# A change to a kernel

A Trainium2 kernel in raw Bass. Each change is traced through the code before it is run; then its result is given, and at the end why.

## The inputs

From the reference program:

~~~python
kernel_name = 'mk_xattn_ffn_d2_seqx_r4_9eacf6'
~~~

The reference program's inputs, by name, type and shape:

~~~text
x: float32 [8, 100, 256]
ctx_768: float32 [8, 361, 192]
mask_BxS2_bf1: bool [8, 361]
L0_xattn_Wq: float32 [256, 256]
L0_xattn_bq: float32 [256]
L0_xattn_Wk: float32 [192, 256]
L0_xattn_bk: float32 [256]
L0_xattn_Wv: float32 [192, 256]
L0_xattn_bv: float32 [256]
L0_xattn_Wo: float32 [256, 256]
L0_xattn_bo: float32 [256]
L0_ffn_Wg: float32 [256, 8]
L0_ffn_bg: float32 [8]
L0_ffn_W1: float32 [8, 256, 1024]
L0_ffn_b1: float32 [8, 1024]
L0_ffn_W2: float32 [8, 1024, 256]
L0_ffn_b2: float32 [8, 256]
L1_xattn_g_norm: float32 [256]
L1_xattn_Wq: float32 [256, 512]
L1_xattn_Wkv: float32 [192, 1024]
L1_xattn_null_kv: float32 [2, 64]
L1_xattn_q_scale: float32 [64]
L1_xattn_k_scale: float32 [64]
L1_xattn_Wo: float32 [512, 256]
L1_xattn_g_out: float32 [256]
L1_ffn_router_w: float32 [64, 256]
L1_ffn_e_bias: float32 [64]
L1_ffn_Wg: float32 [64, 256, 128]
L1_ffn_Wu: float32 [64, 256, 128]
L1_ffn_Wd: float32 [64, 128, 256]
L1_ffn_SWg: float32 [256, 256]
L1_ffn_SWu: float32 [256, 256]
L1_ffn_SWd: float32 [256, 256]
~~~

## The kernel

This version passes the check below. Parts that the changes do not touch are left out, as marked.

~~~python
import numpy as np
import concourse.bass as bass
from concourse import mybir
F32 = mybir.dt.float32
F32R = mybir.dt.float32r
I32 = mybir.dt.int32
U32 = mybir.dt.uint32
U8 = mybir.dt.uint8
ACT = mybir.ActivationFunctionType
ALU = mybir.AluOpType
AX = mybir.AxisListType
P = 128
# ... lines 13 to 18 stand in the diff
SCALE0 = 16 ** -0.5
LOOK = 3
AHEAD = 2
NPB = 4
SLOT_V = 3 * 512
def build(nc, a):
    sb = nc.alloc_sbuf_tensor
    sem = nc.alloc_semaphore
    psum = nc.alloc_psum_tensor("psum", [P, 8, 512], F32)
    x = sb("x", [NQ, B + 1, D], F32)
    ident = sb("ident", [P, P], F32)
# ... lines 30 to 36 left out
    kT_all = sb("kT_all", [P, 4 * (B + 1) * (NKV + 1)], F32)
    vals_at = nc.sbuf_base
    v_all = sb("v_all", [P, B, 3, 512], F32)
    qT_all = sb("qT_all", [P, 4 * (B + 1) * NQ], F32)
    q0_all = qT_all[:, 0:4 * B * NQ].rearrange("p (r c n) -> p r c n", r=2, c=2)
    qm_at = nc.sbuf_base
    qm = [sb(f"qm{p}", [P, 16, NQ], F32) for p in range(2)]
    vs = [sb(f"vs{p}", [P, 3, 512], F32) for p in range(2)]
    probs_at = nc.sbuf_base
    probs = sb("probs", [NQ, NPB, 2, NKV + 1], F32)
    negmax = sb("negmax", [NQ, NPB, 2], F32)
    sums = sb("sums", [NQ, 2, 16], F32)
    inv_sums = sb("inv_sums", [NQ, 16], F32)
    probsT = [sb("probsT0", [P, 3, 2 * NQ], F32)]
    probsT1_at = nc.sbuf_base
    probsT.append(sb("probsT1", [P, 3, 2 * NQ], F32))
# ... lines 53 to 59 stand in the diff
        "q (c n) -> q c n", c=2)]
    CTX0 = B + 1
    xn = sb("xn", [NQ, D], F32)
    xnT = sb("xnT", [P, 2, NQ], F32)
    headmask = sb("headmask", [P, 8], F32)
    parity = sb("parity", [P, 2], F32)
    bo0_rows = vs[0][0:NQ, 0, 0:D]
    probsT0 = [probsT[0], probsT[1], vs[1][:, :, 0:2 * NQ], vs[1][:, :, 256:256 + 2 * NQ]]
    row_top = sb("row_top", [NQ, NPB, 2], F32)
    early = sb("early", [P, (B + 1) * D], F32)
    wq0, wk0, wv0, wo0 = (early[:, k * 2 * D:(k + 1) * 2 * D].rearrange("p (c n) -> p c n", c=2) for k in range(4))
    wk0 = wk0[0:DCC]
    wv0 = wv0[0:DCC + 1]
# ... lines 73 to 81 left out
    vals_arena = v_all[:, :, :, :].rearrange("p b t n -> p (b t n)")
    def carve(arena, at, shape):
        n = int(np.prod(shape))
        view = arena[:, at[0]:at[0] + n]
        at[0] += n
        names = " ".join("abc"[:len(shape)])
        return view.rearrange(f"p ({names}) -> p {names}", **{k: v for k, v in zip("abc", shape)})
    def carve_r(name, base, at, shape):
        n = int(np.prod(shape))
        view = nc.alloc_sbuf_tensor_at(name, [P, n], F32R, offset=base + 4 * at[0])[:, :]
        at[0] += n
# ... lines 93 to 95 left out
    w1_e = [carve(vals_arena, at_v, (2, H0)) for _ in range(2)]
    w2_e = [carve(vals_arena, at_v, (HC, D)) for _ in range(2)]
# ... lines 98 to 118 left out
    route_b = sb("route_b", [P, B, E0], F32)
    counts = sb("counts", [P, B, E0], F32)
    per_expert = sb("per_expert", [P, 4, E0], F32)
    per_expert_i = sb("per_expert_i", [P, 3, E0], I32)
    block_starts = sb("block_starts", [P, MAXB], F32)
    slot_f = sb("slot_f", [NQ, B], F32)
    slot = sb("slot", [NQ, B], U32)
    zeros = sb("zeros", [P, D], F32)
    xs_dram = nc.dram_tensor("xs_dram", [(NBLK + 2) * P, D], F32, kind="Internal").ap()
    ys_dram = nc.dram_tensor("ys_dram", [NBLK * P, D], F32, kind="Internal").ap()
    HD1, SCALE1 = 64, 8.0
# ... lines 130 to 147 stand in the diff
    mask_bias = [flat(ctx_nat[p])[0:NQ, 0:NKV + 1] for p in range(2)]
    wo1 = sb("wo1", [P, 4, D], F32)
    g_norm = sb("g_norm", [NQ, D], F32)
    g_out = sb("g_out", [NQ, D], F32)
    turn = sb("turn", [NQ, NPB], F32)
    pool_turn = sb("pool_turn", [1, 1], F32)
    flt_max = sb("flt_max", [NQ, 1], F32)
    mask_u8 = sb("mask_u8", [NQ, B + 1, NKV], U8)
    null_row = sb("null_row", [P, HD1], F32)
    null_col = sb("null_col", [P, 1], F32)
    null_ss = sb("null_ss", [P, 1], F32)
# ... lines 159 to 185 left out
    stage_arena = nc.alloc_sbuf_tensor_at("stage_arena", [P, 3136], F32, offset=qm_at)[:, :]
# ... lines 187 to 193 left out
    we = [carve(vals_arena, at_v, (WALL,)) for _ in range(2)]
    we_high = [carve_r(f"we_high{p}", vals_at, at_v, (WALL,)) for p in range(2)]
    we_low = [carve_r(f"we_low{p}", vals_at, at_v, (WALL,)) for p in range(2)]
    h1T = carve(vals_arena, at_v, (B * NQ,))
    h1_high = [carve_r(f"h1_high{p}", vals_at, at_v, (B * NQ,)) for p in range(2)]
    group2 = vals_arena[0:NQ, at_v[0]:at_v[0] + 4 * B * G1 * 4].rearrange("q (k n) -> q k n", k=4)
    h1_low = [carve_r(f"h1_low{p}", vals_at, at_v, (B * NQ,)) for p in range(2)]
    coef = carve(vals_arena, at_v, (B, E1))[0:NQ]
    work2 = carve(vals_arena, at_v, (B, E1))[0:NQ]
    iota64 = sb("iota64", [E1, E1], F32)
    e_col = sb("e_col", [E1, 1], F32)
    group_sum = carve(vals_arena, at_v, (B, G1))[0:NQ]
    group_kept = carve(vals_arena, at_v, (B, G1))[0:NQ]
    top8 = carve(vals_arena, at_v, (B, 8))[0:NQ]
    weight_sum = sb("weight_sum", [NQ, B], F32)
    taken = carve(vals_arena, at_v, (E1,))[0:NQ]
    used = sb("used", [E1, 4], F32)
    place = carve(vals_arena, at_v, (E1,))[0:E1]
# ... lines 212 to 221 left out
    ctx_loaded = [sem(f"ctx_loaded{p}") for p in range(2)]
    ctxT_in_psum, ctxT_ready = sem("ctxT_in_psum"), sem("ctxT_ready")
# ... lines 224 to 237 left out
    xs_loaded, ys_in_psum, ys_stored = sem("xs_loaded"), sem("ys_in_psum"), sem("ys_stored")
# ... lines 239 to 245 left out
    w1x_high, w1x_split = sem("w1x_high"), sem("w1x_split")
    ctxT_split = sem("ctxT_split")
    const1_loaded = sem("const1_loaded")
    w1x_loaded = sem("w1x_loaded")
    null_v_stored = sem("null_v_stored")
# ... lines 251 to 254 left out
    v1_in_psum = sem("v1_in_psum")
# ... lines 256 to 269 left out
    k1_in_psum = sem("k1_in_psum")
# ... lines 271 to 302 left out
    class Attn0:
        def __init__(s):
            s.kT = kT_all[:, 0:2 * B * NKV].rearrange("p (c n) -> p c n", c=2)
# ... lines 306 to 322 left out
    NK1 = NKV + 1
    class Attn1:
        def __init__(s):
# ... lines 326 to 330 left out
            s.transposed = sem("L1_transposed")
            s.probsT_ready = sem("L1_probsT_ready")
            s.attended = sem("L1_attended")
            s.out_taken = sem("L1_out_taken")
            s.tok_ready = sem("L1_tok_ready")
            s.inv_ready = sem("L1_inv_ready")
            s.normalised = sem("L1_normalised")
            s.tokT_in_psum = sem("L1_tokT_in_psum")
            s.tokT_ready = sem("L1_tokT_ready")
            s.projected = sem("L1_projected")
            s.added = sem("L1_added")
# ... lines 342 to 347 stand in the diff
    q_ps = psum[:, 7, 0:2 * NQ].rearrange("p (c n) -> p c n", c=2)
    xnT1_ps = psum[:, 7, 0:2 * NQ].rearrange("p (c n) -> p c n", c=2)
    k1_ps = psum[:, 2:5, :]
    v1_ps = [psum[:, k, :] for k in (5, 6, 5)]
    q1_ps = psum[:, 7, :]
    score_ps = [psum[:, 2 * k:2 * k + 2, :] for k in range(2)]
    pT_ps = psum[:, 4:6, :].rearrange("p a (t n) -> p (a t) n", t=2)[:, 0:3, 0:2 * NQ]
    o_ps = psum[:, 6, 0:4 * NQ].rearrange("p (g n) -> p g n", g=4)
    y_ps = psum[:, 7, :]
    rows = [P, P, TAIL]
    rows1 = [P, P, TAIL + 1]
    def sp_load0(sp):
        sp.dma_start(x[:, 1:B + 1, :], a["x"].rearrange("b q d -> q b d")).then_inc(x_loaded, 16)
        sp_ctx(sp, 0, 0)
        for dst, src in (
            (wk0[:, :, :], a["L0_xattn_Wk"].rearrange("(c p) n -> p c n", p=DCC)),
            (wv0[0:DCC, :, :], a["L0_xattn_Wv"].rearrange("(c p) n -> p c n", p=DCC)),
            (wv0[DCC:DCC + 1, 1, :], a["L0_xattn_bv"].rearrange("(o n) -> o n", o=1)),
            (bk0[:, :], a["L0_xattn_bk"].rearrange("(c p) -> p c", p=P)),
            (wq0[:, :, :], a["L0_xattn_Wq"].rearrange("(c p) n -> p c n", p=P)),
            (bq0[:, :], a["L0_xattn_bq"].rearrange("(c p) -> p c", p=P)),
        ):
            sp.dma_start(dst, src, allow_slow_non_contiguous=True).then_inc(w0_loaded, 16)
        sp_ctx(sp, 1, 1)
        for dst, src in (
            (wo0[:, :, :], a["L0_xattn_Wo"].rearrange("(c p) n -> p c n", p=P)),
            (bo0_rows, a["L0_xattn_bo"].rearrange("(o n) -> o n", o=1).broadcast_to([NQ, D])),
        ):
# ... lines 376 to 384 stand in the diff
                sp.wait_ge(ctxT_in_psum, 2 * i + p - 1)
                sp_ctx(sp, 2 * i + p, p)
        sp.wait_ge(ctxT_in_psum, B - 1)
        sp.sem_inc(ctx_loaded[0], 32)
    def pool_consts(pool):
        nc.gpsimd.memset(ident[:, :], 0.0).then_inc(consts_ready, 1)
        nc.gpsimd.memset(headmask[:, :], 1.0).then_inc(consts_ready, 1)
        nc.gpsimd.memset(eps_col[:, :], EPS).then_inc(consts_ready, 1)
        nc.gpsimd.memset(ones_row[:, :], 1.0).then_inc(consts_ready, 1)
        pool.wait_ge(consts_ready, 4)
        for p in range(2):
            nc.gpsimd.memset(ctxT0[p][DCC:DCC + 1], 1.0).then_inc(consts_ready, 1)
            pool.wait_ge(consts_ready, 5 + p)
        nc.gpsimd.affine_select(out=ident[:, :], in_=ident[:, :], compare_op=ALU.not_equal, fill=1.0, base=0,
# ... lines 399 to 430 left out
    def dve_project0(dve):
# ... lines 432 to 439 left out
        with dve.Fori(0, B) as b:
# ... lines 441 to 445 left out
            nc.vector.tensor_copy(
                v_all[:, b, 0:FULL, :].rearrange("p t (h e) -> p (t h) e", e=32)[:, :, 0:16],
                v_ps[:, 0:FULL, :].rearrange("p t (h e) -> p (t h) e", e=16)).then_inc(v_stored, 1)
            nc.vector.tensor_copy(
                v_all[0:TAIL, b, FULL, :].rearrange("p (h e) -> p h e", e=32)[:, :, 0:16],
                v_ps[0:TAIL, FULL, :].rearrange("p (h e) -> p h e", e=16)).then_inc(v_stored, 1)
    def pe_project0(pe):
        pe.wait_ge(consts_ready, N_FIRST)
        def transpose_ctx(p, loaded):
            pe.wait_ge(ctx_loaded[p], loaded)
            for c in range(2):
                for t in range(3):
                    last = nc.tensor.transpose(ctxT_ps[:, c, t * P:t * P + rows[t]],
                                               ctx_nat[p][0:rows[t], t, c * DCC:(c + 1) * DCC],
                                               ident[0:rows[t], 0:rows[t]])
# ... lines 461 to 463 left out
        with pe.Fori(0, B // 2) as i:
            for p in range(2):
                b = 2 * i + p
                pe.wait_ge(ctxT_ready, b + 1)
                for m in range(2):
                    for c in range(2):
                        last = nc.tensor.matmul(k_ps[:, m, :], wk0[:, c, m * P:(m + 1) * P], ctxT0[p][0:DCC, c, :],
# ... lines 471 to 473 left out
                for c in range(2):
                    last = nc.tensor.transpose(xnT_ps[:, c, :], xn[:, c * P:(c + 1) * P], ident[0:NQ, 0:NQ])
# ... lines 476 to 478 left out
                for t in range(3):
                    for c in range(2):
                        last = nc.tensor.matmul(v_ps[0:rows[t], t, :], ctxT0[p][0:DCC + c, c, t * P:t * P + rows[t]],
                                                wv0[0:DCC + c, c, :], start=(c == 0), stop=(c == 1))
# ... lines 483 to 489 left out
    def act_project0(act):
# ... lines 491 to 496 left out
        def take_ctx(n, p):
            act.wait_ge(ctxT_in_psum, n + 1)
            nc.scalar.activation(ctxT0[p][0:DCC], ctxT_ps, ACT.Copy).then_inc(ctxT_ready, 1)
        take_ctx(0, 0)
        with act.Fori(0, B // 2) as i:
            for p in range(2):
                b = 2 * i + p
                act.wait_ge(k_in_psum, b + 1)
                for m in range(2):
                    nc.scalar.activation(A0.kT[:, m, bass.ds(b * NKV, NKV)], k_ps[:, m, :], ACT.Identity,
# ... lines 507 to 525 left out
    def pe_attend0(pe):
        def scores(m):
# ... lines 528 to 530 left out
            for strip, r in heads:
                at = slice(32 * strip, 32 * strip + 32)
                last = nc.tensor.matmul(psum[0:NQ, strip, 0:NKV], q0_all[at, r, c, b * NQ:(b + 1) * NQ],
                                        A0.kT[at, c, b * NKV:(b + 1) * NKV], start=True, stop=True)
            last.then_inc(A0.scores_ready, 1)
        def transposes(n):
# ... lines 537 to 539 left out
            for t in range(3):
                for hh in range(2):
                    last = nc.tensor.transpose(pT_ps[0:rows[t], t, hh * NQ:(hh + 1) * NQ],
                                               probs[:, n % NPB, hh, t * P:t * P + rows[t]], ident[0:NQ, 0:NQ])
            last.then_inc(A0.transposed, 1)
        def weighted(m):
# ... lines 546 to 549 left out
            for t in range(3):
                for strip, r in heads:
                    h = head0(c, strip, r)
                    at = 32 * (h % 4)
                    last = nc.tensor.matmul(o_ps[at:at + 32, h // 4, :], v_all[0:rows[t], b, t, 32 * h:32 * h + 32],
                                            probsT0[(2 * m + strip // 2) % 4][0:rows[t], t,
# ... lines 556 to 559 left out
        def finish_transpose(b):
            pe.wait_ge(A0.out_taken, b + 1)
            for g in range(4):
                last = nc.tensor.transpose(y_ps[0:NQ, g * P:(g + 1) * P], oT[:, g, :], ident[:, :])
            last.then_inc(A0.tok_ready, 1)
        def finish_transpose_back(b):
            pe.wait_ge(A0.normalised, b + 1)
            for c in range(2):
                last = nc.tensor.transpose(y_ps[:, c * NQ:(c + 1) * NQ], o_tok[:, c * P:(c + 1) * P],
                                           ident[0:NQ, 0:NQ])
# ... lines 570 to 591 left out
    def act_attend0(act):
        def exps(n):
            act.wait_ge(A0.clamped, 2 * n + 2)
            for hh in range(2):
                row = probs[:, n % NPB, hh, 0:NKV]
                last = nc.scalar.activation(row, row, ACT.Exp, bias=negmax[:, n % NPB, hh:hh + 1])
            last.then_inc(A0.exp_done, 1)
        def take(n):
            act.wait_ge(A0.transposed, n + 1)
            nc.scalar.activation(probsT0[n % 4][:, 0:FULL, :], pT_ps[:, 0:FULL, :], ACT.Copy).then_inc(A0.probsT_ready, 1)
        def take_tail(n):
            nc.scalar.activation(probsT0[n % 4][0:TAIL, FULL, :], pT_ps[0:TAIL, FULL, :], ACT.Copy
                                 ).then_inc(A0.probsT_ready, 1)
        def finish_take(b):
            act.wait_ge(A0.attended, b + 1)
            nc.scalar.activation(oT[:, :, :], o_ps, ACT.Copy).then_inc(A0.out_taken, 1)
        def finish_takeT(b):
            act.wait_ge(A0.tokT_in_psum, b + 1)
            nc.scalar.activation(o_tokT[:, 0:2, :], y_ps[:, 0:2 * NQ].rearrange("p (c n) -> p c n", c=2), ACT.Copy
# ... lines 611 to 629 left out
    def pool_attend0(pool):
        for n in range(2 * M0):
# ... lines 632 to 634 left out
            pair = probs[:, n % NPB, :, 0:NKV]
            nc.gpsimd.tensor_scalar(pair, pair, CLAMP, -CLAMP, ALU.min, ALU.max).then_inc(A0.clamped, 1)
    def dve_attend0(dve):
        def clip(n):
# ... lines 639 to 641 left out
            for hh in range(2):
                last = nc.vector.tensor_scalar(probs[:, n % NPB, hh, 0:NKV], psum[0:NQ, n % 2 * 2 + hh, 0:NKV], -CLAMP, None,
                                               ALU.max, ALU.max, accum_out=row_top[:, n % NPB, hh:hh + 1])
            last.then_inc(A0.clipped, 1)
        def take_tail(n):
            dve.wait_ge(A0.transposed, n + 1)
            nc.vector.tensor_copy(probsT0[n % 4][0:TAIL, FULL, :], pT_ps[0:TAIL, FULL, :]).then_inc(A0.probsT_ready, 1)
# ... lines 649 to 678 left out
    xnT_all_ps = [psum[:, k, 0:4 * NQ].rearrange("p (b c n) -> p b c n", b=2, c=2) for k in range(4)]
    logits_ps = psum[0:NQ, 4, 0:B * E0].rearrange("p (b e) -> p b e", b=B)
    ranks_ps = psum[0:NQ, 5, 0:B * E0].rearrange("p (b e) -> p b e", b=B)
    totals_ps = psum[:, 6, 0:B * E0].rearrange("p (b e) -> p b e", b=B)
    xsT_ps = psum[:, 0, 0:2 * P].rearrange("p (c n) -> p c n", c=2)
    b1_ps = psum[:, 1, 0:E0 * HC]
    hid_ps = [psum[:, 2 + k, :].rearrange("p (m n) -> p m n", m=4) for k in range(2)]
    ys_ps = psum[:, 6, 0:D]
# ... lines 687 to 765 left out
        before = route_a[:, :].rearrange("p (b e k) -> p b e k", b=B, e=E0)
# ... lines 767 to 776 left out
    def act_gate(act):
        act.wait_ge(ln_stats, 2 * B)
        nc.scalar.activation(std[:, B - 1:B], mv[:, B - 1:B, 1], ACT.Sqrt, bias=eps_col[0:NQ, :]).then_inc(ln_std, 1)
        for k in range(B // 2):
            act.wait_ge(xnT_in_psum, B + 2 * k + 2)
            nc.scalar.activation(xnT0[:, :, 2 * k * NQ:2 * (k + 1) * NQ].rearrange("p c (b n) -> p b c n", b=2),
                                 xnT_all_ps[k], ACT.Copy).then_inc(xnT_ready, 2)
        act.wait_ge(g_centred, 1)
        nc.scalar.activation(logits[:, :, :], logits[:, :, :], ACT.Exp).then_inc(g_exp, 1)
    def pe_gate(pe):
        pe.wait_ge(gate_loaded, 32)
        pe.wait_ge(A0.added, B)
        for b in range(B):
            pe.wait_ge(xn_ready, B + b + 1)
            for c in range(2):
                last = nc.tensor.transpose(xnT_all_ps[b // 2][:, b % 2, c, :], xn_all[:, b, c * P:(c + 1) * P],
                                           ident[0:NQ, 0:NQ])
# ... lines 794 to 811 left out
    def split_ctx1(pool, n, p):
        pool.wait_ge(ctxT_ready, n)
        nc.gpsimd.tensor_tensor(ctxT_low[p][:, :, :], ctxT_full[:, :, :], ctxT_high[p][:, :, :].bitcast(F32), ALU.subtract
# ... lines 815 to 831 left out
    def each_block(e, run):
        def within(n):
            return nc.s_assert_within(n, 0, NBLK - 1, skip_runtime_bounds_check_because=
                                      "all experts take NBLK blocks at most")
# ... lines 836 to 847 left out
    def sp_experts(sp):
# ... lines 849 to 851 left out
        def load(e, p):
            sp.dma_start(w1_e[p], a["L0_ffn_W1"].rearrange("e (c q) h -> q (e c) h", q=P)[:, bass.ds(2 * e, 2), :]
                         ).then_inc(w1_loaded[p], 16)
            sp.dma_start(w2_e[p], a["L0_ffn_W2"].rearrange("e (m q) d -> q (e m) d", q=P)[:, bass.ds(HC * e, HC), :]
                         ).then_inc(w2_loaded[p], 16)
        def block(n, i, p, first):
            if first:
                with sp.If(i > 0 if p == 0 else i < E0 // 2 - 1):
                    sp.wait_ge(expert_begun, 2 * i + p + 1)
                    load(nc.s_assert_within(2 * i + p + 1, 1, E0 - 1, skip_runtime_bounds_check_because=
                                            "after the last expert there is none to load"), 1 - p)
            sp.wait_ge(ys_ready, n + 2)
            sp.dma_start(ys_dram[bass.ds(n * P, P), :], ys_rows).then_inc(ys_stored, 16)
        load(0, 0)
# ... lines 866 to 877 stand in the diff
            pe.wait_ge(xs_loaded, 16 * n + 16)
            for c in range(2):
                last = nc.tensor.transpose(xsT_ps[:, c, :], xs_rows[:, c * P:(c + 1) * P], ident[:, :])
            last.then_inc(rows_used, 1)
        def block(n, i, p, first):
            pe.wait_ge(xsT_ready, n + 1)
            if first:
                pe.wait_ge(w1_loaded[p], 16 * i + 16)
            for m in range(HC):
                for c in range(2):
                    last = nc.tensor.matmul(hid_ps[m // 4][:, m % 4, :], w1_e[p][:, c, m * P:(m + 1) * P],
# ... lines 889 to 901 left out
            last.then_inc(ys_in_psum, 1)
        pe.wait_ge(slots_ready, 2)
        transpose_ctx1(pe, 0, 32)
        pe.wait_ge(ctxT_split, 1)
        pe.sem_inc(ys_ready, 1)
        pe.wait_ge(biases_loaded, 32)
        nc.tensor.transpose(b1_ps, b1_rows[:, :], ident[0:E0 * HC, 0:E0 * HC]).then_inc(b1_in_psum, 1)
        take_rows(0)
        each_block(pe, block)
    def take_ctx1(act, n, p, first=False):
# ... lines 912 to 919 stand in the diff
        def block(n, i, p, first):
            if first:
                act.wait_ge(b1_ready, 2 * i + p + 2)
            for half in range(2):
                act.wait_ge(hidden_in_psum, 2 * n + half + 1)
                for m in range(4 * half, 4 * half + 4):
                    last = nc.scalar.activation(hT[:, m, :], hid_ps[half][:, m % 4, :], ACT.Silu,
                                                bias=b1_col[p][:, m:m + 1])
                last.then_inc(hidden_ready, 1)
            act.wait_ge(rows_used, n + 2)
# ... lines 930 to 958 left out
    def sp_load1(sp):
        for dst, src in (
# ... lines 961 to 963 left out
            (mask_u8[:, 0:B, :], a["mask_BxS2_bf1"].rearrange("(o b) n -> o b n", o=1).broadcast_to([NQ, B, NKV])),
            (mask_u8[:, B, :], a["mask_BxS2_bf1"][0:1, :].broadcast_to([NQ, NKV])),
            (null_row[:, :], a["L1_xattn_null_kv"][0:1, :].broadcast_to([P, HD1])),
        ):
            sp.dma_start(dst, src).then_inc(const1_loaded, 16)
        for half in range(2):
            rows64 = slice(half * HD1, (half + 1) * HD1)
            for col, src in (
                (null_col, a["L1_xattn_null_kv"][0, :]),
                (q_scale_col, a["L1_xattn_q_scale"]),
                (k_scale_col, a["L1_xattn_k_scale"]),
            ):
                sp.dma_start(col[rows64, :], src.rearrange("(d o) -> d o", o=1), allow_slow_non_contiguous=True
                             ).then_inc(const1_loaded, 16)
    N_CONST1 = 12
# ... lines 979 to 1005 stand in the diff
        pool.wait_ge(consts_ready, N_CONSTS + N_MOE_CONSTS + 2)
        pool.wait_ge(const1_loaded, 16 * N_CONST1)
        nc.gpsimd.memset(flt_max[:, :], FLT_MAX).then_inc(mask_null, 1)
        nc.gpsimd.tensor_scalar(q1_scale[:, :], q1_scale[:, :], q_scale_col[:, 0:1], k_scale_col[:, 0:1], ALU.mult,
                                ALU.mult).then_inc(consts_ready, 1)
    def pool_mask_clear(pool):
        pool.wait_ge(ctxT_in_psum, CTX0 + B + 1)
        for p in range(2):
            nc.gpsimd.memset(mask_bias[p][:, NKV:NKV + 1], 0.0).then_inc(mask_null, 1)
    def act_mask_bias(act, b, p):
# ... lines 1016 to 1022 stand in the diff
        for k, (w, high, low) in enumerate(((wk1, wk1_high, wk1_low), (wv1, wv1_high, wv1_low))):
            pool.wait_ge(w1x_high, k + 1)
            nc.gpsimd.tensor_tensor(low, w, high.bitcast(F32), ALU.subtract).then_inc(w1x_split, 1)
    def dve_project1(dve):
        total = all_blocks(dve)
        dve.wait_ge(ys_stored, 16 * total + 16)
        dve.wait_ge(xs_loaded, 16 * total + 32)
        dve.wait_ge(null_norm, 2)
        mark(nc.vector.tensor_scalar(null_ss[:, :], null_ss[:, :], 1e-12, None, ALU.max))
        marked(dve)
# ... lines 1033 to 1036 left out
        nc.vector.tensor_copy(
            A1.kT.rearrange("p c (b n) -> p c b n", n=NK1)[:, :, :, NKV],
# ... lines 1039 to 1047 left out
        with dve.Fori(0, B // 2) as i:
            for p in range(2):
# ... lines 1050 to 1082 left out
                nc.vector.tensor_reduce(key_ss[:, 0:FULL, :], k_tok_full.rearrange("p t (h e) -> p t h e", e=HD1),
                                        AX.X, ALU.add).then_inc(k1_ss, 1)
                dve.wait_ge(k1_squared, 2 * b + 2)
                nc.vector.tensor_reduce(key_ss[0:TAIL, FULL, :], heads(k_tok[FULL][0:TAIL, :]), AX.X, ALU.add
                                        ).then_inc(k1_ss, 1)
                invert(key_ss[:, :, :], k1_norm, b, k1_inv)
                each = key_ss[:, :, :].unsqueeze(3).broadcast_to([P, 3, 8, HD1])
                for t in range(3):
                    nc.vector.tensor_tensor(heads(k_tok[t][0:rows[t], :]), heads(k1_ps[0:rows[t], t, :]),
                                            each[0:rows[t], t], ALU.mult).then_inc(k1_scaled, 1)
                dve.wait_ge(q1_squared, b + 1)
                nc.vector.tensor_reduce(q_ss[:, :], heads(o_tok[:, :]), AX.X, ALU.add).then_inc(q1_ss, 1)
                invert(q_ss[:, :], q1_norm, b, q1_inv)
                nc.vector.tensor_tensor(heads(o_tok[:, :]), heads(q1_ps[0:NQ, :]),
                                        q_ss[:, :].unsqueeze(2).broadcast_to([NQ, 8, HD1]), ALU.mult
# ... lines 1098 to 1124 stand in the diff
                    last = nc.tensor.transpose(xnT1_ps[:, c, :], xn[:, c * P:(c + 1) * P], ident[0:NQ, 0:NQ])
                last.then_inc(xnT_in_psum, 1)
                pe.wait_ge(xnT_ready, 2 * B + b + 1)
# ... lines 1128 to 1136 stand in the diff
                        last = nc.tensor.transpose(k1_ps[:, t, c * P:c * P + rows[t]],
                                                   k_tok[t][0:rows[t], c * P:(c + 1) * P], ident[0:rows[t], 0:rows[t]])
                    last.then_inc(kT1_in_psum, 1)
                pe.wait_ge(q1_scaled, b + 1)
                for c in range(4):
                    last = nc.tensor.transpose(q1_ps[:, c * NQ:(c + 1) * NQ], o_tok[:, c * P:(c + 1) * P],
                                               ident[0:NQ, 0:NQ])
                last.then_inc(qT1_in_psum, 1)
    def act_project1(act):
        def keep_v(b, t):
            act.wait_ge(v1_in_psum, 3 * b + t + 1)
            nc.scalar.activation(v_all[0:rows[t], b, t, :], v1_ps[t][0:rows[t], :], ACT.Copy).then_inc(v1_stored, 1)
# ... lines 1149 to 1155 left out
        with act.Fori(0, B // 2) as i:
            for p in range(2):
# ... lines 1158 to 1161 left out
                act.wait_ge(k1_in_psum, b + 1)
                nc.scalar.activation(k_tok_full, k1_ps[:, 0:FULL, :], ACT.Square).then_inc(k1_squared, 1)
                nc.scalar.activation(k_tok[FULL][0:TAIL, :], k1_ps[0:TAIL, FULL, :], ACT.Square).then_inc(k1_squared, 1)
# ... lines 1165 to 1174 left out
                for t in range(3):
                    act.wait_ge(kT1_in_psum, 3 * b + t + 1)
                    nc.scalar.activation(A1.kT[:, :, bass.ds(b * NK1 + t * P, rows[t])],
                                         k1_ps[:, t, :].rearrange("p (c n) -> p c n", c=4)[:, :, 0:rows[t]], ACT.Copy
                                         ).then_inc(kT1_stored, 1)
                act.wait_ge(qT1_in_psum, b + 1)
                nc.scalar.activation(A1.qT[:, :, bass.ds(b * NQ, NQ)],
                                     q1_ps[:, 0:4 * NQ].rearrange("p (c n) -> p c n", c=4), ACT.Copy,
# ... lines 1183 to 1185 left out
    def pe_attend1(pe):
        def scores(n):
# ... lines 1188 to 1190 left out
            for hh in range(2):
                at = slice(HD1 * hh, HD1 * hh + HD1)
                last = nc.tensor.matmul(score_ps[n % 2][0:NQ, hh, 0:NK1], A1.qT[at, s, b * NQ:(b + 1) * NQ],
                                        A1.kT[at, s, b * NK1:(b + 1) * NK1], start=True, stop=True)
            last.then_inc(A1.scores_ready, 1)
        def transposes(n):
            pe.wait_ge(A1.exp_done, n + 1)
            for t in range(3):
                for hh in range(2):
                    last = nc.tensor.transpose(pT_ps[0:rows1[t], t, hh * NQ:(hh + 1) * NQ],
                                               probs[:, n % NPB, hh, t * P:t * P + rows1[t]], ident[0:NQ, 0:NQ])
            last.then_inc(A1.transposed, 1)
        def weighted(n):
# ... lines 1204 to 1207 left out
            for t in range(3):
                for hh in range(2):
                    at = slice(HD1 * hh, HD1 * hh + HD1)
                    h = 2 * s + hh
                    last = nc.tensor.matmul(o_ps[at, s, :], v_all[0:rows1[t], b, t, HD1 * h:HD1 * h + HD1],
# ... lines 1213 to 1216 left out
        def finish_transpose(b):
# ... lines 1218 to 1220 left out
            for g in range(4):
                last = nc.tensor.transpose(y_ps[0:NQ, g * P:(g + 1) * P], oT[:, g, :], ident[:, :])
            last.then_inc(A1.tok_ready, 1)
        def finish_transpose_back(b):
            pe.wait_ge(A1.normalised, b + 1)
            for c in range(4):
                last = nc.tensor.transpose(y_ps[:, c * NQ:(c + 1) * NQ], o_tok[:, c * P:(c + 1) * P],
                                           ident[0:NQ, 0:NQ])
# ... lines 1229 to 1247 left out
    def act_attend1(act):
# ... lines 1249 to 1258 left out
        def take(n):
            act.wait_ge(A1.transposed, n + 1)
            nc.scalar.activation(probsT[n % 2][:, 0:FULL, :], pT_ps[:, 0:FULL, :], ACT.Copy)
            nc.scalar.activation(probsT[n % 2][0:rows1[2], FULL, :], pT_ps[0:rows1[2], FULL, :], ACT.Copy
                                 ).then_inc(A1.probsT_ready, 1)
        def finish_take(b):
            act.wait_ge(A1.attended, b + 1)
            nc.scalar.activation(oT[:, :, :], o_ps, ACT.Copy).then_inc(A1.out_taken, 1)
        def finish_takeT(b):
            act.wait_ge(A1.tokT_in_psum, b + 1)
            nc.scalar.activation(o_tokT[:, :, :], y_ps[:, 0:4 * NQ].rearrange("p (c n) -> p c n", c=4), ACT.Copy
# ... lines 1270 to 1366 left out
    def dve_add1(dve):
# ... lines 1368 to 1384 left out
        for k, half in enumerate(HALVES):
            dve.wait_ge(ln_std, N_STD1 + 3 + k)
            cols = slice(half[0], half[-1] + 1)
            step(dve, nc.vector.reciprocal(rstd[:, cols], std[:, cols]))
# ... lines 1389 to 1391 left out
    def act_add1(act):
        act.wait_ge(ln_stats, 5 * B)
        nc.scalar.activation(std[:, B - 1:B], mv[:, B - 1:B, 1], ACT.Sqrt, bias=eps_col[0:NQ, :]).then_inc(ln_std, 1)
        for k in range(2):
            cols = slice(k * B // 2, (k + 1) * B // 2)
            act.wait_ge(ln_stats, 5 * B + (k + 1) * B // 2)
            nc.scalar.activation(std[:, cols], mv[:, cols, 1], ACT.Sqrt, bias=eps_col[0:NQ, :]).then_inc(ln_std, 1)
    gu_ps = [psum[:, k, 0:HT] for k in range(4)]
    yT_ps = [psum[:, 4 + k, 0:HT] for k in range(4)]
    coefT_ps = [psum[0:E1, 5, 0:5 * NQ], psum[0:E1, 6, 0:(B - 5) * NQ]]
    r_logits_ps = psum[0:NQ, 4, :].rearrange("q (b e) -> q b e", b=B)
    r_wT_ps = psum[:, 6, 0:2 * E1].rearrange("p (c e) -> p c e", c=2)
    r_count_ps = psum[0:E1, 7, 0:1]
    r_before_ps = psum[0:E1, 7, 8:9]
    r_total_ps = psum[0:E1, 7, 16:17]
    r_list_ps = psum[0:1, 7, 64:64 + E1]
    sh_y_ps = [psum[0:NQ, k, :].rearrange("q (b d) -> q b d", b=2) for k in range(4)]
# ... lines 1409 to 1421 left out
    def sp_experts1(sp):
        def load(i, p):
            n = 2 * i + p
            e = sp.value_load(expert_list[0:1, bass.ds(n, 1)], min_val=0, max_val=E1 - 1)
            sp.wait_ge(we_split, 4 * i + p + 3)
            for at, name in ((0, "Wg"), (2 * H1, "Wu")):
                sp.dma_start(we[p][:, at:at + 2 * H1].rearrange("q (c h) -> q c h", c=2),
                             a["L1_ffn_" + name].rearrange("e (c q) h -> q (e c) h", q=P)[
                                 :, bass.ds(2 * e, 2), :]).then_inc(we_loaded[p], 16)
            sp.dma_start(we[p][:, WGU:WALL], a["L1_ffn_Wd"].rearrange("e q d -> (e q) d")[
                bass.ds(e * H1, H1), :]).then_inc(we_loaded[p], 16)
# ... lines 1433 to 1439 left out
        load(0, 0)
        with sp.Fori(0, E1 // (2 * PAIRS)) as o:
            with sp.If(2 * PAIRS * o < total):
                with sp.Fori(0, PAIRS) as k:
                    i = o * PAIRS + k
                    with sp.If(2 * i < total):
                        load(i, 1)
# ... lines 1447 to 1449 left out
                        load(i + 1, 0)
    def pe_gate1(pe):
        pe.wait_ge(router_loaded, 32)
        pe.wait_ge(A1.added, B)
        for c in range(2):
            last = nc.tensor.transpose(r_wT_ps[:, c, :], router_rows[:, c * P:(c + 1) * P], ident[0:E1, 0:E1])
        last.then_inc(r_wT_in_psum, 1)
        pe.wait_ge(r_wT_ready, 1)
        for b in range(B):
            pe.wait_ge(xn_ready, 3 * B + b + 1)
            for c in range(2):
                last = nc.tensor.transpose(xnT_all_ps[b // 2][:, b % 2, c, :], z_all[:, b + 1, c * P:(c + 1) * P],
                                           ident[0:NQ, 0:NQ])
# ... lines 1463 to 1469 left out
    def pe_shared(pe):
        pe.wait_ge(sh_loaded, 48)
        pe.wait_ge(xnT_ready, 4 * B)
        for m in range(2):
            for half in range(2):
                for k, w in enumerate((swg, swu)):
# ... lines 1476 to 1487 left out
        for b in range(B):
# ... lines 1489 to 1496 left out
            if b == 5:
                pe.wait_ge(route_step, 5)
                for bb in range(B):
                    at = bb % 5 * NQ
                    last = nc.tensor.transpose(coefT_ps[bb // 5][:, at:at + NQ], coef[:, bb, :], ident[0:NQ, 0:NQ])
                last.then_inc(route_sums, 1)
    def act_shared(act):
        act.wait_ge(r_wT_in_psum, 1)
        nc.scalar.activation(routerT, r_wT_ps, ACT.Copy).then_inc(r_wT_ready, 1)
        for k in range(B // 2):
            act.wait_ge(xnT_in_psum, 3 * B + 2 * k + 2)
            nc.scalar.activation(xnT_all[:, :, 2 * k * NQ:2 * (k + 1) * NQ].rearrange("p c (b n) -> p b c n", b=2),
                                 xnT_all_ps[k], ACT.Copy).then_inc(xnT_ready, 2)
        act.wait_ge(xnT_ready, 4 * B)
        nc.scalar.activation(xT_high, xnT_all, ACT.Copy).then_inc(x_high_ready, 1)
        act.wait_ge(gate_logits, 2 * B)
        nc.scalar.activation(scores1, r_logits_ps, ACT.Sigmoid).then_inc(r_scores, 1)
        for m in range(2):
            for half in range(2):
# ... lines 1516 to 1521 left out
                nc.scalar.activation(sh_u[half], gu_ps[2 * half + 1], ACT.Copy).then_inc(sh_u_taken, 1)
        act.wait_ge(sh_h_ready, 4)
        act.wait_ge(route_sums, 4)
        for k, cols in enumerate((slice(0, 5 * NQ), slice(5 * NQ, B * NQ))):
            nc.scalar.activation(coefT[:, cols], coefT_ps[k], ACT.Copy).then_inc(coefT_taken, 1)
# ... lines 1527 to 1538 left out
    def dve_route1(dve):
# ... lines 1540 to 1546 left out
        high, low = grid(0, 4), grid(1, 4)
        nc.vector.tensor_tensor(high, eights[:, :, 0:4], eights[:, :, 4:8], ALU.max)
        step(dve, nc.vector.tensor_tensor(low, eights[:, :, 0:4], eights[:, :, 4:8], ALU.min))
        for n, to in ((2, 2), (1, 0)):
            top, second = grid(to, n), grid(to + 1, n)
            below = work1.rearrange("q b e -> q (b e)")[:, 0:B * G1 * n].rearrange("q (g n) -> q g n", n=n)
            nc.vector.tensor_tensor(top, high[:, :, 0:n], high[:, :, n:2 * n], ALU.max)
            nc.vector.tensor_tensor(below, high[:, :, 0:n], high[:, :, n:2 * n], ALU.min)
            step(dve, nc.vector.tensor_tensor(second, low[:, :, 0:n], low[:, :, n:2 * n], ALU.max))
            step(dve, nc.vector.tensor_tensor(second, second, below, ALU.max))
            high, low = top, second
        step(dve, nc.vector.tensor_tensor(group_sum[:, :, :].rearrange("q b (g o) -> q (b g) o", o=1), high, low, ALU.add))
# ... lines 1559 to 1597 left out
    def pe_experts1(pe):
# ... lines 1599 to 1606 left out
        def gate_up(i, p):
            n = 2 * i + p
            pe.wait_ge(we_split, 4 * i + p + 1 + 4)
            for half in range(2):
                tok = slice(half * HT, (half + 1) * HT)
                pe.wait_ge(h1_full, 2 * n + half + 1)
                for k in range(2):
                    for c in range(2):
                        col = slice((2 * k + c) * H1, (2 * k + c + 1) * H1)
                        ps = gu_ps[2 * half + k]
                        nc.tensor.matmul(ps, we_high[p][:, col], xT_high[:, c, tok], start=(c == 0), stop=False)
                        nc.tensor.matmul(ps, we_high[p][:, col], xT_low[:, c, tok], start=False, stop=False)
                        last = nc.tensor.matmul(ps, we_low[p][:, col], xT_high[:, c, tok], start=False, stop=(c == 1))
                    last.then_inc(gu_in_psum, 1)
        def down(i, p):
            n = 2 * i + p
            pe.wait_ge(we_split, 4 * i + 2 + p + 1 + 4)
            for half in range(2):
                pe.wait_ge(h1_ready, 2 * n + half + 1 + 2)
                tok = slice(half * HT, (half + 1) * HT)
                for c in range(2):
                    col = slice(WGU + c * P, WGU + (c + 1) * P)
                    ps = yT_ps[2 * half + c]
                    nc.tensor.matmul(ps, we_low[p][:, col], h1_high[p][:, tok], start=False, stop=False)
                    nc.tensor.matmul(ps, we_high[p][:, col], h1_high[p][:, tok], start=False, stop=False)
                    last = nc.tensor.matmul(ps, we_high[p][:, col], h1_low[p][:, tok], start=False, stop=False)
# ... lines 1633 to 1646 left out
        for b in range(B):
            if b % (B // 2) == 0:
                pe.wait_ge(yT_taken, 2 * (b // (B // 2)) + 2)
            for c in range(2):
                last = nc.tensor.transpose(sh_y_ps[b // 2][:, b % 2, c * P:(c + 1) * P], sh_hT[:, c, b * NQ:(b + 1) * NQ],
                                           ident[:, :])
            if b % 2 == 1:
                last.then_inc(out_in_psum, 1)
    def act_experts1(act):
        def split_gate_up(i, p):
            act.wait_ge(we_loaded[p], 48 * i + 48)
            act.wait_ge(gu_in_psum, 4 * (2 * i + p) + 4)
            nc.scalar.activation(we_high[p][:, 0:WGU], we[p][:, 0:WGU], ACT.Copy).then_inc(we_high_ready, 1)
        def split_down(i, p):
            act.wait_ge(y1_in_psum, 4 * (2 * i + p) + 4)
            nc.scalar.activation(we_high[p][:, WGU:WALL], we[p][:, WGU:WALL], ACT.Copy).then_inc(we_high_ready, 1)
        def hidden(i, p):
# ... lines 1664 to 1668 left out
            for half in range(2):
                act.wait_ge(h1_full, 2 * n + half + 1 + 2)
                tok = slice(half * HT, (half + 1) * HT)
                nc.scalar.activation(h1_high[p][:, tok], h1T[:, tok], ACT.Copy).then_inc(h1_high_ready, 1)
# ... lines 1673 to 1686 left out
        for half in range(2):
            for c in range(2):
                act.wait_ge(experts_done, 2 * half + c + 1)
                nc.scalar.activation(sh_hT[:, c, half * HT:(half + 1) * HT], yT_ps[2 * half + c], ACT.Copy
                                     ).then_inc(yT_taken, 1)
    def pool_experts1(pool):
        def split(i, p, part, cols):
            pool.wait_ge(we_high_ready, 4 * i + 2 * part + p + 1)
            nc.gpsimd.tensor_tensor(we_low[p][:, cols], we[p][:, cols], we_high[p][:, cols].bitcast(F32), ALU.subtract
                                    ).then_inc(we_split, 1)
        def hidden(i, p):
            n = 2 * i + p
            for half in range(2):
                tok = slice(half * HT, (half + 1) * HT)
# ... lines 1701 to 1707 left out
        split(0, 0, 0, slice(0, WGU))
        total = pool.value_load(n_used[0:1, 0:1], min_val=0, max_val=E1)
        with pool.Fori(0, E1 // (2 * PAIRS)) as o:
            with pool.If(2 * PAIRS * o < total):
                with pool.Fori(0, PAIRS) as k:
                    i = o * PAIRS + k
                    with pool.If(2 * i < total):
                        split(i, 1, 0, slice(0, WGU))
                        for p in range(2):
                            split(i, p, 1, slice(WGU, WALL))
                        hidden(i, 0)
                        split(i + 1, 0, 0, slice(0, WGU))
                        hidden(i, 1)
    def dve_experts1(dve):
# ... lines 1722 to 1733 left out
        for k in range(4):
            dve.wait_ge(sh_y_in_psum, k + 1)
            two = x[:, 2 * k + 1:2 * k + 3, :]
            nc.vector.tensor_tensor(two, two, sh_y_ps[k], ALU.add).then_inc(sh_added, 1)
# ... lines 1738 to 1749 left out
        for k in range(4):
            dve.wait_ge(out_in_psum, k + 1)
            two = x[:, 2 * k + 1:2 * k + 3, :]
            nc.vector.tensor_tensor(two, two, sh_y_ps[k], ALU.add).then_inc(x_final, 1)
    with nc.Block() as block:
        @block.sync
        def _(sp):
# ... lines 1757 to 1765 left out
            for k in range(2):
                sp.wait_ge(x_final, 2 * k + 2)
                half = slice(k * B // 2, (k + 1) * B // 2)
# ... lines 1769 to 1831 left out
_INS = ["x", "ctx_768", "mask_BxS2_bf1", "L0_xattn_Wq", "L0_xattn_bq", "L0_xattn_Wk", "L0_xattn_bk", "L0_xattn_Wv",
        "L0_xattn_bv", "L0_xattn_Wo", "L0_xattn_bo", "L0_ffn_Wg", "L0_ffn_bg", "L0_ffn_W1", "L0_ffn_b1", "L0_ffn_W2",
        "L0_ffn_b2", "L1_xattn_g_norm", "L1_xattn_Wq", "L1_xattn_Wkv", "L1_xattn_null_kv", "L1_xattn_q_scale",
# ... lines 1835 to 1852 left out
~~~

## The check

Each version is built for the chip and then run in the instruction-level simulator with its race detector on. The run must end, and the outputs must be finite and agree with the reference within bounds. A version can fail by a data race, a semaphore race, a deadlock, NaN or inf, wrong values, a read of memory that it has not written, or a refusal by the build. The simulator fills memory that was never written with NaN and refuses most reads of bytes that still belong to an earlier tile.

## Change 1, to the kernel above

~~~diff
--- before.py
+++ after.py
@@ -13,6 +13,7 @@
 B, NQ, D = 8, 100, 256
 NKV, DC = 361, 192
 DCC = DC // 2
+DREST = DC - 128
 FULL, TAIL = 2, NKV - 2 * P
 EPS = 1e-5
 CLAMP = 10000.0
@@ -53,7 +54,7 @@
     oT = sb("oT", [P, 4, NQ], F32)
     o_tok = sb("o_tok", [NQ, 512], F32)
     o_tokT = sb("o_tokT", [P, 4, NQ], F32)
-    ctx_nat = [sb(f"ctx_nat{p}", [P, 3, DC], F32) for p in range(2)]
+    ctx_nat = [sb(f"ctx_nat{p}", [P, 3, 2 * P], F32) for p in range(2)]
     ctxT_at = nc.sbuf_base
     ctxT = sb("ctxT", [DCC + 1, 2, NKV], F32)
     ctxT0 = [ctxT[:, :, :], probs[0:DCC + 1].rearrange("q a b n -> q (a b n)")[:, 0:2 * NKV].rearrange(
@@ -130,18 +131,18 @@
     FLT_MAX = float(np.finfo(np.float32).max)
     flat = lambda t: t[:, :, :].rearrange("p a b -> p (a b)")
     two = lambda v: v[:, 0:1024].rearrange("p (c n) -> p c n", c=2)
-    wk1, wv1 = (two(vals_arena[:, 6 * SLOT_V + k * 1024:])[0:DCC] for k in range(2))
+    wk1, wv1 = (two(vals_arena[:, 6 * SLOT_V + k * 1024:]) for k in range(2))
     wk1_high, wk1_low, wv1_high, wv1_low = (
-        two(nc.alloc_sbuf_tensor_at(n, [DCC, 1024], F32R, offset=qm_at + 4 * 1024 * k)[:, :])
+        two(nc.alloc_sbuf_tensor_at(n, [P, 1024], F32R, offset=qm_at + 4 * 1024 * k)[:, :])
         for k, n in enumerate(("wk1_high", "wk1_low", "wv1_high", "wv1_low")))
-    ctxT_full = nc.alloc_sbuf_tensor_at("ctxT_full", [DCC, 2, NKV], F32, offset=qm_at + 4 * 1024 * 4)
+    ctxT_full = nc.alloc_sbuf_tensor_at("ctxT_full", [P, 2, NKV], F32, offset=qm_at + 4 * 1024 * 4)
     wq1 = two(early[:, :])
     k_tok_full = early[:, 1024:2048].rearrange("p (t n) -> p t n", t=2)
     k_tok = [k_tok_full[:, 0, :], k_tok_full[:, 1, :], flat(probsT[0])[:, 0:512]]
     probs_row = probs[:, :, :, :].rearrange("q a b n -> q (a b n)")
     y_tok = probs_row[:, 0:2 * D].rearrange("q (p d) -> q p d", p=2)
     y_row = probs_row[:, 2 * D:3 * D]
-    ctxT_high, ctxT_low = ([nc.alloc_sbuf_tensor_at(f"ctxT_{n}{p}", [DCC, 2, NKV], F32R, offset=at[p])
+    ctxT_high, ctxT_low = ([nc.alloc_sbuf_tensor_at(f"ctxT_{n}{p}", [P, 2, NKV], F32R, offset=at[p])
                             for p in range(2)] for n, at in (
         ("high", (ctxT_at, probs_at + 4 * (3 * D + 2 * (NKV + 3)))),
         ("low", (probs_at + 4 * 3 * D, probsT1_at))))
@@ -342,6 +343,7 @@
             s.stats_ready = sem("L1_stats_ready")
     A1 = Attn1()
     ctxT_ps = psum[0:DCC, 0:2, 0:NKV]
+    ctxT1_ps = psum[:, 0:2, 0:NKV]
     k_ps = psum[:, 2:4, 0:NKV]
     v_ps = psum[:, 4:6, :].rearrange("p a (t n) -> p (a t) n", t=2)
     xnT_ps = psum[:, 6, 0:2 * NQ].rearrange("p (c n) -> p c n", c=2)
@@ -376,9 +378,15 @@
             sp.dma_start(dst, src).then_inc(wo0_loaded, 16)
     def sp_ctx(sp, b, p):
         src = a["ctx_768"][b]
-        sp.dma_start(ctx_nat[p][:, 0:FULL, :], src[0:FULL * P, :].rearrange("(t p) d -> p t d", p=P)
+        sp.dma_start(ctx_nat[p][:, 0:FULL, 0:DC], src[0:FULL * P, :].rearrange("(t p) d -> p t d", p=P)
                      ).then_inc(ctx_loaded[p], 16)
-        sp.dma_start(ctx_nat[p][0:TAIL, FULL, :], src[FULL * P:NKV, :]).then_inc(ctx_loaded[p], 16)
+        sp.dma_start(ctx_nat[p][0:TAIL, FULL, 0:DC], src[FULL * P:NKV, :]).then_inc(ctx_loaded[p], 16)
+    def sp_ctx1(sp, b, p):
+        sp_ctx(sp, b, p)
+        src = a["ctx_768"][b][:, P:DC]
+        sp.dma_start(ctx_nat[p][:, 0:FULL, DC:2 * P], src[0:FULL * P, :].rearrange("(t p) d -> p t d", p=P)
+                     ).then_inc(ctx_loaded[p], 16)
+        sp.dma_start(ctx_nat[p][0:TAIL, FULL, DC:2 * P], src[FULL * P:NKV, :]).then_inc(ctx_loaded[p], 16)
     def sp_project0(sp):
         with sp.Fori(1, B // 2) as i:
             for p in range(2):
@@ -866,12 +874,11 @@
         load(1, 1)
         each_block(sp, block)
     def transpose_ctx1(pe, p, loaded):
-        pe.wait_ge(ctx_loaded[p], 32 * (B // 2 + 1 - p) + loaded)
-        for c in range(2):
-            for t in range(3):
-                last = nc.tensor.transpose(ctxT_ps[:, c, t * P:t * P + rows[t]],
-                                           ctx_nat[p][0:rows[t], t, c * DCC:(c + 1) * DCC],
-                                           ident[0:rows[t], 0:rows[t]])
+        pe.wait_ge(ctx_loaded[p], 32 * (B // 2 + 1 - p) + 2 * loaded)
+        for t in range(3):
+            cols = slice(t * P, t * P + rows[t])
+            nc.tensor.transpose(ctxT1_ps[:, 0, cols], ctx_nat[p][0:rows[t], t, 0:P], ident[0:rows[t], 0:rows[t]])
+            last = nc.tensor.transpose(ctxT1_ps[:, 1, cols], ctx_nat[p][0:rows[t], t, P:2 * P], ident[0:rows[t], 0:rows[t]])
         last.then_inc(ctxT_in_psum, 1)
     def pe_experts(pe):
         def take_rows(n):
@@ -912,8 +919,8 @@
         act.wait_ge(ctxT_in_psum, n)
         if not first:
             act.wait_ge(ctxT_split, n - 1 - CTX0)
-        nc.scalar.activation(ctxT_full[:, :, :], ctxT_ps, ACT.Copy)
-        nc.scalar.activation(ctxT_high[p][:, :, :], ctxT_ps, ACT.Copy).then_inc(ctxT_ready, 1)
+        nc.scalar.activation(ctxT_full[:, :, :], ctxT1_ps, ACT.Copy)
+        nc.scalar.activation(ctxT_high[p][:, :, :], ctxT1_ps, ACT.Copy).then_inc(ctxT_ready, 1)
     def act_experts(act):
         def load_rows(n):
             act.dma_start(xs_rows, xs_dram[bass.ds(n * P, P), :]).then_inc(xs_loaded, 16)
@@ -979,27 +986,25 @@
     def sp_load1_weights(sp):
         sp.wait_ge(A0.added, B)
         for p in range(2):
-            sp_ctx(sp, p, p)
-        wkv = a["L1_xattn_Wkv"].rearrange("(c p) n -> p c n", p=DCC)
-        sp.dma_start(wk1, wkv[:, :, 0:512]).then_inc(w1x_loaded, 16)
-        sp.dma_start(wv1, wkv[:, :, 512:1024]).then_inc(w1x_loaded, 16)
+            sp_ctx1(sp, p, p)
+        for w, at in ((wk1, 0), (wv1, 512)):
+            src = a["L1_xattn_Wkv"][:, at:at + 512]
+            sp.dma_start(w[:, 0, :], src[0:P, :]).then_inc(w1x_loaded, 16)
+            for k in range(2):
+                sp.dma_start(w[k * DREST:(k + 1) * DREST, 1, :], src[P:DC, :]).then_inc(w1x_loaded, 16)
         sp.dma_start(wq1, a["L1_xattn_Wq"].rearrange("(c p) n -> p c n", p=P)).then_inc(w1x_loaded, 16)
     def sp_project1(sp):
-        def load(b, p):
-            src = a["ctx_768"][b]
-            sp.dma_start(ctx_nat[p][:, 0:FULL, :], src[0:FULL * P, :].rearrange("(t p) d -> p t d", p=P)
-                         ).then_inc(ctx_loaded[p], 16)
-            sp.dma_start(ctx_nat[p][0:TAIL, FULL, :], src[FULL * P:NKV, :]).then_inc(ctx_loaded[p], 16)
         sp.wait_ge(ys_stored, 16 * all_blocks(sp) + 16)
+        sp.wait_ge(w1x_split, 2)
         for h in range(8):
             sp.dma_start(v_all[TAIL:TAIL + 1, :, FULL, h * HD1:(h + 1) * HD1],
                          a["L1_xattn_null_kv"][1:2, :].unsqueeze(1).broadcast_to([1, B, HD1])).then_inc(null_v_stored, 16)
         with sp.Fori(1, B // 2) as i:
             for p in range(2):
                 sp.wait_ge(ctxT_in_psum, CTX0 + 2 * i + p - 1)
-                sp_ctx(sp, 2 * i + p, p)
+                sp_ctx1(sp, 2 * i + p, p)
         sp.wait_ge(ctxT_in_psum, CTX0 + B - 1)
-        sp_ctx(sp, 0, 0)
+        sp_ctx1(sp, 0, 0)
     def pool_consts1(pool):
         nc.gpsimd.memset(q1_scale[:, :], -SCALE1).then_inc(consts_ready, 1)
         nc.gpsimd.memset(key_ss[:, :, :], 1.0).then_inc(consts_ready, 1)
@@ -1016,7 +1021,7 @@
         nc.scalar.activation(mask_bias[p][:, 0:NKV], mask_u8[:, b, :], ACT.Identity, bias=flt_max[:, 0:1],
                              scale=-FLT_MAX).then_inc(mask_ready, 1)
     def act_split_weights1(act):
-        act.wait_ge(w1x_loaded, 48)
+        act.wait_ge(w1x_loaded, 16 * 7)
         nc.scalar.activation(wk1_high, wk1, ACT.Copy).then_inc(w1x_high, 1)
         nc.scalar.activation(wv1_high, wv1, ACT.Copy).then_inc(w1x_high, 1)
     def pool_split_weights1(pool):
@@ -1098,27 +1103,34 @@
                                         ).then_inc(q1_scaled, 1)
     X2_STEPS = 12
     def pe_project1(pe):
-        def times(p, ps, t, high, low):
-            for c in range(2):
-                cols = slice(t * P, t * P + rows[t])
-                nc.tensor.matmul(ps, ctxT_high[p][:, c, cols], high[:, c, :], start=(c == 0), stop=False)
-                nc.tensor.matmul(ps, ctxT_high[p][:, c, cols], low[:, c, :], start=False, stop=False)
-                last = nc.tensor.matmul(ps, ctxT_low[p][:, c, cols], high[:, c, :], start=False, stop=(c == 1))
+        def first_rows(p, ps, t, high, low):
+            cols = slice(t * P, t * P + rows[t])
+            nc.tensor.matmul(ps, ctxT_high[p][:, 0, cols], high[:, 0, :], start=True, stop=False)
+            nc.tensor.matmul(ps, ctxT_high[p][:, 0, cols], low[:, 0, :], start=False, stop=False)
+            nc.tensor.matmul(ps, ctxT_low[p][:, 0, cols], high[:, 0, :], start=False, stop=False)
+        def rest_rows(p, tiles, high, low):
+            for x_part, w_part in ((ctxT_high[p], high), (ctxT_high[p], low), (ctxT_low[p], high)):
+                for k, (ps, t) in enumerate(tiles):
+                    at = slice(k * DREST, (k + 1) * DREST)
+                    last = nc.tensor.matmul(ps, x_part[at, 1, t * P:t * P + rows[t]], w_part[at, 1, :],
+                                            start=False, stop=(x_part is ctxT_low[p]))
             return last
         pe.wait_ge(w1x_split, 2)
         with pe.Fori(0, B // 2) as i:
             for p in range(2):
                 b = 2 * i + p
                 pe.wait_ge(ctxT_split, b + 1)
-                for t in range(3):
+                keys = [(k1_ps[0:rows[t], t, :], t) for t in range(3)]
+                for ps, t in keys:
                     pe.wait_ge(kT1_stored, 3 * b + t + 1)
-                    last = times(p, k1_ps[0:rows[t], t, :], t, wk1_high, wk1_low)
-                last.then_inc(k1_in_psum, 1)
-                def values(t):
-                    times(p, v1_ps[t][0:rows[t], :], t, wv1_high, wv1_low).then_inc(v1_in_psum, 1)
+                    first_rows(p, ps, t, wk1_high, wk1_low)
+                    if t == 1:
+                        rest_rows(p, keys[0:2], wk1_high, wk1_low)
+                rest_rows(p, keys[2:3], wk1_high, wk1_low).then_inc(k1_in_psum, 1)
                 pe.wait_ge(experts_taken, 1)
                 transpose_ctx1(pe, 1 - p, 32 * i + 32 * (p + 1))
-                values(0)
+                values = [(v1_ps[t][0:rows[t], :], t) for t in range(3)]
+                first_rows(p, *values[0], wv1_high, wv1_low)
                 pe.wait_ge(xn_ready, 2 * B + b + 1)
                 pe.wait_ge(qT1_stored, b + 1)
                 for c in range(2):
@@ -1128,9 +1140,11 @@
                 for c in range(2):
                     last = nc.tensor.matmul(q1_ps[0:NQ, :], xnT[:, c, :], wq1[:, c, :], start=(c == 0), stop=(c == 1))
                 last.then_inc(q1_in_psum, 1)
-                values(1)
+                first_rows(p, *values[1], wv1_high, wv1_low)
+                rest_rows(p, values[0:2], wv1_high, wv1_low).then_inc(v1_in_psum, 2)
                 pe.wait_ge(v1_stored, 3 * b + 1)
-                values(2)
+                first_rows(p, *values[2], wv1_high, wv1_low)
+                rest_rows(p, values[2:3], wv1_high, wv1_low).then_inc(v1_in_psum, 1)
                 for t in range(3):
                     pe.wait_ge(k1_scaled, 3 * b + t + 1)
                     for c in range(4):
~~~

### Trace

1. The diff, hunk by hunk.
 - `DREST` = 64.
 - `ctx_nat[p]` grows from [P,3,192] to [P,3,256].
 - `wk1`, `wv1`, the four high/low weights, `ctxT_full`, `ctxT_high` and `ctxT_low` go from 96 to 128 partitions.
 - `ctxT1_ps` is new: banks 0-1, 128 partitions.
 - `sp_ctx` writes columns 0:192. `sp_ctx1` adds columns 192:256 and two more increments.
 - `transpose_ctx1` has new slices and a new threshold. `take_ctx1` reads `ctxT1_ps`.
 - The weight loads become seven DMAs, and the wait becomes 112.
 - `sp_project1` gains `sp.wait_ge(w1x_split, 2)` and loses an unused `load`.
 - `pe_project1` splits each product into 128 rows plus 64 rows, and `v1_in_psum` is raised by 2, then 1.

2. Is every context byte written before it is transposed? Columns 128:192 of the source go to 128:192 through `sp_ctx` and to `DC:2 * P` = 192:256 through the two new DMAs. The tail is 361-256 = 105 rows, and the transposes read `0:rows[t]`. Columns 0:128 yield contraction rows 0:127. Columns 128:256 yield rows 128:191 twice, on partitions 0:63 and 64:127. All 361 columns of both banks are written on 128 partitions before ACT reads them.

3. Do the `ctx_loaded` counts agree? In layer 0, index 0 gets four loads of 32 plus `sem_inc` 32 = 160, and index 1 gets 128, which matches `32 * (B // 2 + 1 - p)`. Each layer 1 load now adds 64.
 - First transpose: 160+64.
 - i=0: p=0 waits on index 1 for 128+64; p=1 waits on index 0 for 160+128.
 - i=2: p=0 waits for 128+192.
 - i=3: p=1 waits for 160+320.
 Index 0 has five layer 1 loads (the early one, i=1..3, the last), hence 480; index 1 has four, hence 384. All thresholds are full totals.

4. Can a reload overwrite `ctx_nat` before its transpose? `CTX0` is 9, and the expert-phase transpose makes `ctxT_in_psum` 10. Reload i=1,p=0 waits 10; i=1,p=1 waits 11, the first transpose of buffer 1; i=3,p=1 waits 15; the last waits 16, a transpose of buffer 0. Each threshold names the last reader. `pool_mask_clear` waits 18, after the final transpose, so the mask alias (362 of 768 columns) is safe.

5. What do partitions 96:127 newly overlap? `wv1` is at arena columns 10240:11264. Batch 6, t=2 of `v_all` is 6*1536+1024 = 10240 to 10752, and the null rows go to partition 105 of exactly that slot. Previously `wv1` stopped at partition 95. The added wait needs both Pool subtractions, and the second follows `w1x_high` 2, after ACT read `wv1`. Both readers have therefore finished before the null DMA, and the 112 wait puts the loads earlier still. This overlap is closed.

6. The other views: a `ctxT` buffer takes 2*361*4 = 2888 bytes. `ctxT_high0` fits the reserved bytes of `ctxT`. In `probs` (11584 bytes), `ctxT_low0` is 3072:5960 and `ctxT_high1` is 5984:8872. `ctxT_low1` runs 488 bytes past `probsT1` into `oT`, an attention buffer also overlapped at 96 partitions before. `ctxT_full` ends at 19272 from `qm_at`, within the 25088 of `qm` and `vs`. The fixed growth is 1536 bytes for `ctx_nat`; the total cannot be formed.

7. Are the weights complete? `w[:, 0, :]` takes rows 0:127, and both halves of `w[..., 1, :]` take rows 128:191. That is 3+3+1 = 7 DMAs, 112. The ACT and Pool splits cover all 128 partitions.

8. Is the arithmetic right? `first_rows` does three K=128 products with `start=True` only on the first. `rest_rows` does the same three products at K=64, tile k at partitions 64k of both operands. For keys, t=0 accumulates in bank 2 from the low half and t=1 in bank 3 from the high half; t=2 uses bank 4. Each sum holds every row once, because each tile uses one copy. All operands keep F32R. Zero regions do not interfere, since the open groups lie in different banks.

9. Do row tiles collide in PSUM? The Trainium skill's PSUM page forbids different row tiles in one bank at once. The pairs are banks 2 and 3, then 5 and 6. Between a K=128 product and a K=64 product the row groups overlap. Value tile 2 returns to bank 5 with K=128, after `v1_stored`. No pair shares a bank.

10. Does an increment on the last tile cover its neighbour? The TensorE page of the Trainium skill says matmuls complete in program order, so `.then_inc(v1_in_psum, 2)` on the bank 6 product also covers bank 5. ACT's waits 3b+1 and 3b+2 are both met, and the tail raises it to 3b+3. Increments of 2 on compute already occur with `xnT_ready`.

11. Can the later signal for value tile 0 hang? It now follows `pe.wait_ge(xnT_ready, 2 * B + b + 1)`; formerly it came before. If ACT called `keep_v(b, 0)` ahead of producing that `xnT_ready`, a cycle would exist. ACT's lines 1158 to 1161 and 1165 to 1174 and the engine that copies `xnT` are left out, so this cannot be decided. After the signal, PE waits `v1_stored` 3b+1, which `keep_v` supplies, so the printed part has no cycle.

12. Are `ctxT_high` and bank reuses ordered? Iteration b starts at `ctxT_split` b+1, past ACT's reads of banks 0-1, before retransposing them. Buffer 1-p is rewritten only after its transpose, queued behind the previous iteration's matmuls on it. Key banks still have `kT1_stored` 3b+t+1 before each first write.

13. The new SP wait for `w1x_split`: its DMAs are issued earlier in `sp_load1_weights`, and PE needs the same count before its loop, so no printed line closes a loop.

14. Weighing: coverage, counts, aliases and bank use agree. The riskiest new access is `wv1` on partition 105, closed by `sp.wait_ge(w1x_split, 2)`. The remaining doubt is the delayed `v1_in_psum`, whose ACT order is not printed. The forecast is a pass, with a hang as the main alternative.

Verdict before the run: it passes the check (chance of passing: 68 in 100).

### Result

The version passed the check.

## Why change 1 passed

A near version failed with a data race:

~~~text
RaceCondition: Single-core race (core 0)
WRITE(v_all) without proper synchronization with prior op READ(v_all) which is Pool instruction #178, but this WRITE is only synchronized with Pool instructions through #176. The current op is SDMA packets on HWDGE queue of SP (qSPDynamicHW) engines 0,1,2,3,4,5,6,7 (#85 on engine 0).
Prior Instruction I-925 :  PL TensorTensor wait:S[w1x_high]>=2 out=[dt.float32r@wv1_low_52_set:[[1024, 128], [1, 1024]]] in=[dt.float32@v_all_set+10240:[[12288, 128], [1, 1024]], dt.float32@wv1_high_51_set:[[1024, 128], [1, 1024]]] op=AluOpType.subtract  update:S[w1x_split]++1
[cut]
~~~

From that version to this one:

~~~diff
--- before.py
+++ after.py
@@ -996,4 +996,5 @@
     def sp_project1(sp):
         sp.wait_ge(ys_stored, 16 * all_blocks(sp) + 16)
+        sp.wait_ge(w1x_split, 2)
         for h in range(8):
             sp.dma_start(v_all[TAIL:TAIL + 1, :, FULL, h * HD1:(h + 1) * HD1],
~~~

The change widens `wv1` from 96 to 128 partitions. `wv1` lies in the arena of `v_all` at 6 * 1536 + 1024 = 10240, which is also batch 6, t=2. `sp_project1` writes the null values to `v_all[TAIL:TAIL + 1, :, FULL, ...]`, partition 105, in that same slot. At 96 partitions the two could not meet. Now row 105 of `wv1` may still be read when the DMA lands.

`sp.wait_ge(w1x_split, 2)` keeps it right. The second increment comes from the Pool subtraction of `wv1`, which itself waits for `w1x_high` 2, raised after ACT has read `wv1`. Both readers are done before the DMA.

The near version lacks only that line. Its message names the pair: Pool #178, which reads `v_all_set+10240` over 128 partitions and makes `wv1_low`, against an SP-queue write to `v_all` ordered with Pool only through #176. The write's address is not printed; partition 105 follows from the code. The deciding rule, that a DMA must be ordered after earlier readers of its bytes, is the message's. The older wait on `ys_stored` did not order this read.

No chip run is given (not run); a DMA landing early would corrupt a weight row still being split.

The trace in hindsight. The forecast was right. Step 5 decided it: it found 10240 to 10752 shared on partition 105 and closed it with the added wait, the very line whose absence gave the near version's race. Step 11 left the delayed `v1_in_psum` open because ACT's lines are left out; the pass settles that no deadlock occurs in the simulator. Step 13 rested on an order of SP's calls that stands in left-out lines, and step 6 could not form the space total; the successful build and run settle both for this check.

To carry over. When a tensor that aliases another's storage is widened to more partitions, look for single-row writes into the newly covered partitions that come later than the alias, and find the wait that orders each one after the last reader of the alias.
